# A change to a kernel

A Trainium2 kernel in raw Bass. Each change is traced through the code before it is run; then its result is given, and at the end why.

## The inputs

From the reference program:

~~~python
kernel_name = 'mk_conv_attn_hybrid_d2_conv_nchw128_r2_04ec46'
~~~

The reference program's inputs, by name, type and shape:

~~~text
x: float32 [8, 64, 32, 32]
L0_conv_offset_w: float32 [18, 64, 3, 3]
L0_conv_offset_b: float32 [18]
L0_conv_weight: float32 [64, 64, 3, 3]
L0_conv_bias: float32 [64]
L1_attn_w_q: float32 [1024, 64]
L1_attn_w_k: float32 [1024, 64]
L1_attn_w_v: float32 [1024, 64]
L1_attn_w_o: float32 [64, 1024]
L1_ffn_sigma: float32 [16]
L1_ffn_phi: float32 [2048, 16]
L1_ffn_M_u: float32 [4, 3, 64, 64]
L1_ffn_M_phi_plus: float32 [4, 16, 64, 64]
L1_ffn_M_phi_minus: float32 [4, 16, 64, 64]
L1_ffn_log_weights: float32 [4]
L1_ffn_gumbel: float32 [4]
~~~

## The kernel

This version passes the check below. Parts that the changes do not touch are left out, as marked.

~~~python
from contextlib import ExitStack
import numpy as np
import concourse.bass as bass
from concourse import mybir
F32 = mybir.dt.float32
BF16 = mybir.dt.bfloat16
F32R = mybir.dt.float32r
I32 = mybir.dt.int32
ALU = mybir.AluOpType
ACT = mybir.ActivationFunctionType
AX = mybir.AxisListType
P = 128
B, C, H, W = 8, 64, 32, 32
S = H * W
# ... lines 15 to 18 left out
PIX = HP * HP
NCH = -(-PIX // P)
FRONT = HP + 1
HEADS, E = 16, 64
# ... lines 23 to 25 left out
HB = 512
# ... lines 27 to 31 left out
    def __init__(self, eng, sem, base=0):
        self.eng, self.sem, self.base, self.n = eng, sem, base, 0
# ... lines 34 to 37 left out
def wait_apart(eng, sem, value, apart):
    eng.wait_ge(sem, value)
    eng.sem_inc(apart, 1)
def open_memory(nc, ctx, stage):
    def sb(name, shape, dt=F32):
        return ctx.enter_context(nc.sbuf_tensor(f"{stage}_{name}", shape, dt))
    def ps(name, shape, dt=F32):
        return ctx.enter_context(nc.psum_tensor(f"{stage}_{name}", shape, dt))
    def sem(name):
        return ctx.enter_context(nc.semaphore(f"{stage}_{name}"))
    return sb, ps, sem
def offsets_stage(nc, m, d):
    with ExitStack() as ctx:
        sb, ps, sem = open_memory(nc, ctx, "offsets")
# ... lines 52 to 73 left out
        psO = ps("psO", [P, 2, HB])
        psP = ps("psP", [P, 3, HB])
        psT = ps("psT", [P, HB])
        psA = ps("psA", [P, HB])
# ... lines 78 to 97 left out
        with nc.Block() as block:
            @block.vector
            def _(dve):
# ... lines 101 to 103 left out
                dve.sem_inc(s_pixps, 3)
                dve.sem_inc(s_loop, 1)
                dve.sem_inc(s_offread, 1)
                dve.sem_inc(s_offS, 1)
                dve.sem_inc(s_pixT, 3)
        with nc.Block() as block:
            @block.sync
            def _(sp):
# ... lines 112 to 127 left out
                with sp.Fori(0, G) as g:
                    sp.wait_ge(s_pixT, 3 * g + 3 + 3)
                    for corner in range(4):
                        shift = HP * (corner // 2) + corner % 2
                        rows = d.table[FRONT - shift:FRONT - shift + B * PIX].rearrange(
                            "(g b r) k c -> g b r k c", b=2, r=PIX)
                        for b in range(2):
                            full = (NCH - 1) * P
                            sp.dma_start(
                                rows[g, b, 0:full, corner, :].rearrange("(n p) c -> p n c", p=P),
                                pixT[:, 0:NCH - 1, 64 * b:64 * b + 64]).then_inc(s_table, 16)
                            sp.dma_start(rows[g, b, full:PIX, corner, :],
                                         pixT[0:PIX - full, NCH - 1, 64 * b:64 * b + 64]).then_inc(s_table, 16)
                    sp.wait_ge(s_table, 256 * g + 256)
                    sp.sem_inc(s_loop, 1)
                sp.wait_ge(s_const, 64)
            @block.vector
            def _(dve):
                do = Chain(dve, s_dve)
                dve.wait_ge(s_x, 16 * G)
                for g in range(G):
                    for h in range(2):
                        ins = dve.bn_stats(stats[:, g, h, :], m.X[:, g, h * HB:(h + 1) * HB])
# ... lines 151 to 155 left out
                dve.sem_inc(s_mv, 1)
                dve.wait_ge(s_avg, 1)
                do(dve.tensor_copy(mean[:, :], psA[:, 0:G]))
                do(dve.tensor_tensor(dev[:, :], mv[:, :, 0], mean[:, :], ALU.subtract))
                do(dve.tensor_tensor(dev[:, :], dev[:, :], dev[:, :], ALU.mult))
                do(dve.tensor_tensor(var[:, :], mv[:, :, 1], dev[:, :], ALU.add))
                dve.sem_inc(s_sq, 1)
                dve.wait_ge(s_avg, 2)
                do(dve.tensor_scalar(var[:, :], psA[:, G:2 * G], GN_EPS, None, ALU.add))
                dve.sem_inc(s_sq, 1)
# ... lines 166 to 169 left out
                with dve.Fori(0, G) as g:
                    step = Chain(dve, s_dve, g * N + do.n)
                    dve.wait_ge(s_pixps, 3 * g + 3)
                    dve.tensor_scalar(xpad[:, 1:H + 1, 1:W + 1], m.X[:, g, :].rearrange("p (h w) -> p h w", h=H),
                                      mean[:, bass.ds(g, 1)], rstd[:, bass.ds(g, 1)], ALU.subtract,
# ... lines 175 to 179 left out
                    dve.sem_inc(s_offread, 1)
# ... lines 181 to 186 left out
                    step(dve.tensor_tensor(f_, f_, ab_, ALU.subtract))
                    step(dve.tensor_scalar(f_, f_, float(H - 1), None, ALU.min))
                    step(dve.tensor_tensor(far_, a_, f_, ALU.subtract))
# ... lines 190 to 207 left out
            def _(pe):
# ... lines 209 to 214 left out
                with pe.Fori(0, G) as g:
                    pe.wait_ge(s_xpad, g + 1)
                    pe.wait_ge(s_offS, g + 1)
                    for half in range(2):
                        for tap in range(K2):
                            r, c = H // 2 * half + tap // 3, tap % 3
                            ins = pe.matmul(psO[0:36, half, :], offw[:, tap, :], xpad[:, r:r + H // 2, c:c + W],
# ... lines 222 to 239 left out
            def _(act):
# ... lines 241 to 243 left out
                with act.Fori(0, G) as g:
# ... lines 245 to 248 left out
                    for k, w, n in ((0, 4, P), (1, 4, P), (2, 1, P), (2, 1, PIX - (NCH - 1) * P)):
# ... lines 250 to 254 left out
                        ins = act.activation(pixT[0:n, first:first + w, :].rearrange("p a b -> p (a b)"),
                                             psP[0:n, k, (first % 4) * P:(first % 4 + w) * P], ACT.Copy)
                        if k < 2 or n < P:
                            ins.then_inc(s_pixT, 1)
def deform_stage(nc, m, d):
    with ExitStack() as ctx:
        sb, ps, sem = open_memory(nc, ctx, "deform")
# ... lines 262 to 264 left out
        half = sb("half", [P, K2, 2, C])
# ... lines 266 to 268 left out
        psT = ps("psT", [P, 2, 2, HB])
        psR = ps("psR", [P, 2, HB])
# ... lines 271 to 307 left out
        with nc.Block() as block:
            @block.vector
            def _(dve):
# ... lines 311 to 315 left out
                dve.sem_inc(s_st, 16)
                dve.sem_inc(s_xtst, 16)
                dve.sem_inc(s_gfree[0], 1)
                dve.sem_inc(s_gfree[1], 1)
                dve.sem_inc(s_smpT, 2)
                dve.sem_inc(s_evac, 2)
                dve.sem_inc(s_res, 2)
                dve.sem_inc(s_out, 2)
        with nc.Block() as block:
# ... lines 325 to 359 left out
            def _(dve):
# ... lines 361 to 363 left out
                dve.tensor_tensor(ws[:, 1, :, :], wf[:, :, :], ws[:, 0, :, :].bitcast(F32), ALU.subtract).then_inc(s_wh, 1)
                N = 8
                with dve.Fori(0, G) as g:
                    with dve.Fori(0, NT) as t:
                        for r in range(2):
# ... lines 369 to 374 left out
                            step(dve.tensor_tensor(half[:, :, :, :].rearrange("p k q c -> p k (q c)"),
                                                   gat[:, r, :, 0:2, :].rearrange("p k q c -> p k (q c)"),
                                                   gat[:, r, :, 2:4, :].rearrange("p k q c -> p k (q c)"), ALU.add))
                            dve.sem_inc(s_gfree[r], 1)
                            dve.wait_ge(s_smpT, 2 * it + r + 1)
                            dve.tensor_tensor(smp[:, r, :].rearrange("p (k c) -> p k c", k=K2), half[:, :, 0, :],
                                              half[:, :, 1, :], ALU.add).then_inc(s_smp, 1)
# ... lines 382 to 387 left out
                        dve.sem_inc(s_apart, 1)
# ... lines 389 to 392 left out
                        dve.sem_inc(s_var, 1)
                        dve.wait_ge(s_std, it + 1)
                        step(dve.reciprocal(rstd[:, :], std[:, :]))
                        for r in range(2):
                            ins = dve.tensor_scalar(xn[:, r, :], m.T[:, 2 * g + (r + 1), t, :], mv[:, r, 0:1], rstd[:, r:r + 1],
                                                    ALU.subtract, ALU.mult)
# ... lines 399 to 403 left out
                        dve.tensor_tensor(xt[:, :, C + 1:P], xn[:, :, 1:C], xt[:, :, 1:C].bitcast(F32),
                                          ALU.subtract).then_inc(s_xtl, 1)
                        dve.wait_ge(s_xh, it + 1)
                        dve.tensor_tensor(xT[C:P, :, :], psX[0:C, :, :], xT[0:C, :, :].bitcast(F32),
                                          ALU.subtract).then_inc(s_xT, 1)
# ... lines 409 to 434 left out
            def _(act):
                with act.Fori(0, G) as g:
                    with act.Fori(0, NT) as t:
                        it = g * NT + t
                        act.wait_ge(s_res, 2 * it + 2)
                        act.activation(xs[:, :], m.X[:, g, bass.ds(t * P, P)], ACT.Copy).then_inc(s_xs, 1)
                        for r in range(2):
                            n = it * 2 + r
                            act.wait_ge(s_smpT, n + 3)
                            act.wait_ge(s_res, n + 1)
                            act.activation(smpT[:, r, 0:4, :].rearrange("p k n -> p (k n)"), psT[:, r, 0, :], ACT.Copy)
                            act.activation(smpT[0:C, r, 4, :], psT[0:C, r, 1, 0:P], ACT.Copy).then_inc(s_evac, 1)
                        for r in range(2):
                            n = it * 2 + r
                            act.wait_ge(s_res, n + 3)
                            act.activation(m.T[:, g * 2 + (r + 1), t, :], psR[:, r, 0:C], ACT.Copy).then_inc(s_out, 1)
                        act.wait_ge(s_var, it + 1)
                        act.activation(std[:, :], var[:, :], ACT.Sqrt).then_inc(s_std, 1)
# ... lines 453 to 472 stand in the diff
        [(3, NS - 1, u) for units in UNITS[1] for u in units if u[0] in ("max", "row")]
N_BODY, N_AHEAD = len(ORDER), len(AHEAD)
assert N_BODY % SLOTS == 0
BY_ACT = ("S", "row")
def reads_before(units, n, by_act):
    return sum((u[0] in BY_ACT) == by_act for _, _, u in units[:n])
ACT_AHEAD, DVE_AHEAD = reads_before(AHEAD, N_AHEAD, True), reads_before(AHEAD, N_AHEAD, False)
ACT_BODY, DVE_BODY = reads_before(ORDER, N_BODY, True), reads_before(ORDER, N_BODY, False)
def columns(step):
    tiles = STEPS[step]
    if len(tiles) == 1:
        width = S - P * tiles[0]
        lead = HB - width // 2 if width > HB else 0
        return lead, [(tiles[0], P * tiles[0], lead, lead + width)]
    if tiles[0] > tiles[1]:
        return P, [(tiles[0], S - 2 * P, 0, 2 * P), (tiles[1], P * tiles[1], 2 * P, 2 * P + S - P * tiles[1])]
    first = S - P * tiles[0]
    return 0, [(tiles[0], P * tiles[0], 0, first), (tiles[1], P * tiles[1], first, first + S - P * tiles[1])]
def by_bank(first, end):
    return [(max(first, c), min(end, c + HB)) for c in range(0, S, HB) if max(first, c) < min(end, c + HB)]
def widths(step):
    return sum(S - P * j for j in STEPS[step])
def places(kind):
    return [i for i, (_, _, u) in enumerate(ORDER) if u[0] == kind]
def attention_stage(nc, m, d):
    NIT = B * HEADS // BODY_HEADS
    CB = HEADS // BODY_HEADS
    poff, pstep, ptot = {}, [], 0
    for tiles in STEPS:
        if tiles[0] % 4 == 3:
            ptot += P
        pstep.append(ptot)
        for j in tiles:
            poff[j] = ptot
            ptot += S - P * j
    with ExitStack() as ctx:
        sb, ps, sem = open_memory(nc, ctx, "attention")
        xb = sb("xb", [P, 2, S], F32R)
        wt = sb("wt", [P, 2, 2, 4, P], F32R)
        xt = sb("xt", [P, NT, P], F32R)
        wo = sb("wo", [P, HEADS, E + 1])
        cosT = sb("cosT", [P, S])
        sinT = sb("sinT", [P, S])
        KA = sb("KA", [P, 4, S], F32R)
        QA = sb("QA", [P, 4, S], F32R)
        KB = sb("KB", [P, 4, S], F32R)
        QB = sb("QB", [P, 4, S], F32R)
# ... lines 520 to 525 stand in the diff
        yT = sb("yT", [P, 2, S])
        scaled = sb("scaled", [P, 2, NT, C])
        mx = sb("mx", [P, 2, NT])
        mx_b = sb("mx_b", [P, 2, NT, 2], BF16)
        rec = sb("rec", [P, NT])
        identb = sb("identb", [P, P], BF16)
        mask_f = sb("mask_f", [P, 2, P])
        mask_b = sb("mask_b", [P, 2, P], BF16)
        wvd = yT[0:C, :, :].rearrange("p a (h n) -> p (a h) n", n=P)
        wv = tA[0:C, :, :].rearrange("p a (h n) -> p (a h) n", n=C)
        wod = tB[0:C, :, :].rearrange("p a (h n) -> p (a h) n", n=C)
        pss = ps("pss", [P, SLOTS, S])
        psY = ps("psY", [P, S])
        s_const = sem("const")
        s_init = sem("init")
        s_zero = sem("zero")
        s_ones = sem("ones")
        s_apart = sem("apart")
        s_in = [sem("in0"), sem("in1")]
        s_full = sem("full")
        s_act = sem("act")
        s_dve = sem("dve")
        s_wv = sem("wv")
        s_diff = sem("diff")
        s_wvo = sem("wvo")
        s_xt = [sem("xt0"), sem("xt1")]
        s_pv = sem("pv")
        s_lo = sem("lo")
# ... lines 554 to 561 stand in the diff
        s_y = sem("y")
        with nc.Block() as block:
            @block.sync
            def _(sp):
                sp.dma_start(wv[:, :, :], d.wv).then_inc(s_wv, 16)
                sp.dma_start(wod[:, :, :], d.wo).then_inc(s_wv, 16)
                sp.dma_start(cosT[:, :], d.cos).then_inc(s_const, 16)
                sp.dma_start(sinT[:, :], d.sin).then_inc(s_const, 16)
                sp.dma_start(mask_f[:, :, :], d.masks).then_inc(s_const, 16)
                sp.wait_ge(s_wv, 32)
                sp.wait_ge(s_const, 48)
            @block.tensor
            def _(pe):
                pe.wait_ge(s_diff, 3)
                for h in range(HEADS):
                    ins = pe.matmul(pss[:, 0, C * h:C * h + C], wvd[:, h, :], wod[:, h, :], start=True, stop=True)
                ins.then_inc(s_wvo, 1)
            @block.scalar
            def _(act):
                act.wait_ge(s_init, 2)
                act.wait_ge(s_wvo, 1)
                act.activation(wo[:, :, 0:E], pss[:, 0, :].rearrange("p (h e) -> p h e", h=HEADS), ACT.Copy).then_inc(s_wvo, 1)
            @block.gpsimd
            def _(pool):
                pool.memset(wo[:, :, :], 0.0).then_inc(s_init, 1)
                pool.wait_ge(s_init, 1)
                pool.memset(wo[0:1, :, E:E + 1], 1.0).then_inc(s_init, 1)
# ... lines 589 to 594 left out
            def _(dve):
# ... lines 596 to 598 left out
                for n in range(2):
                    dve.tensor_tensor(wvd[:, :, C * n + 1:C * n + C], wv[:, :, 1:C],
                                      wv[:, :, 0:1].to_broadcast([C, HEADS, C - 1]), ALU.subtract).then_inc(s_diff, 1)
                for t in (QB, KB):
                    dve.memset(t[E:P, 0:4:2, :].bitcast(F32), 0.0)
                    dve.memset(t[0:E, 1:4:2, :].bitcast(F32), 0.0).then_inc(s_zero, 1)
                dve.wait_ge(s_zero, 2)
                dve.memset(KB[E:E + 2, 0:4:2, :].bitcast(F32), 1.0)
                dve.memset(KB[0:2, 1:4:2, :].bitcast(F32), 1.0).then_inc(s_zero, 1)
                dve.tensor_copy(identb[:, :], m.ident[:, :]).then_inc(s_zero, 1)
                dve.wait_ge(s_const, 48)
                dve.tensor_copy(mask_b[:, :, :], mask_f[:, :, :]).then_inc(s_zero, 1)
                dve.sem_inc(s_lo, 2 + NS)
                dve.sem_inc(s_sum, 2)
                dve.sem_inc(s_H, 2)
                dve.sem_inc(s_T, 2)
        with nc.Block() as block:
            @block.sync
            def _(sp):
                def load(r, image, pair):
# ... lines 619 to 631 stand in the diff
                load(0, 0, 0)
# ... lines 633 to 640 stand in the diff
                with sp.Fori(0, B) as b:
# ... lines 642 to 658 stand in the diff
            def _(pe):
                def unit(h, u, slot, it, head=None):
                    kind = u[0]
                    out = pss[:, slot, :]
                    nh = (h + 1) % BODY_HEADS
                    pp = 1 - h // 2
# ... lines 665 to 671 stand in the diff
                                for p0, p1 in by_bank(c0, c1):
                                    pe.matmul(out[:, p0:p1], kt[:, h, P * kt_:P * kt_ + P],
                                              qt[:, h, q0 + p0 - c0:q0 + p1 - c0], start=(a == 0), stop=(a == 1))
                            d0 = c0 + P * kt_ - q0
                            ins = pe.matmul(out[:, d0:d0 + P], identb[:, :], mask_b[:, 1, :], start=False, stop=True,
# ... lines 677 to 684 stand in the diff
                            for p0, p1 in by_bank(first, first + width):
                                p1 = max(p1, p0 + 2 * P)
                                pe.matmul(out[:, p0:p1], QA[:, nh, i * P:(i + 1) * P], KA[:, nh, p0 - first:p1 - first],
                                          start=True, stop=True)
                            first += width
                            ins = pe.matmul(out[:, first - P:first], identb[:, :], mask_b[:, 0, :],
                                            start=False, stop=True, skip_group_check=True)
                    elif kind == "row":
                        pe.wait_ge(s_mx, 2 * BODY_HEADS * it + 2 * h + 4)
                        for i in range(NT):
                            ins = pe.matmul(out[0:2, i * P:(i + 1) * P], mx_b[:, nh % 2, i, :], identb[:, :],
                                            start=True, stop=True)
                    elif kind == "rope":
                        w, c = divmod(u[1], 2)
                        if u[1] == 0:
                            pe.wait_ge(s_in[pp], 32 * (it + 1 + h // 2))
                        for a in range(2):
                            for part in range(2):
                                ins = pe.matmul(out[:, a * HB:(a + 1) * HB], wt[:, pp, part, 2 * (1 - w) + a, :],
                                                xb[:, pp, c * HB:(c + 1) * HB], start=(part == 0), stop=(part == 1))
                    elif kind == "out":
                        project(out, (h - 1) % 2, BODY_HEADS * it + h + 1, head)
                        return
                    ins.then_inc(s_full, 1)
                def project(out, buffer, count, head):
                    pe.wait_ge(s_y, count)
                    for t in range(NT):
                        ins = pe.matmul(out[:, t * P:t * P + E + 1], yT[:, buffer, t * P:(t + 1) * P], wo[:, head, :],
                                        start=True, stop=True)
                    ins.then_inc(s_full, 1)
                keys = [kt_ for tiles in STEPS for kt_ in tiles]
                last_key = [kt_ for kt_ in keys if kt_ < 4][-1], keys[-1]
                def pv(it, h, j, b=None):
# ... lines 718 to 725 stand in the diff
                            for c0, c1 in by_bank(P * kt_, S):
                                c0 = min(c0, c1 - 2 * P)
                                ins = pe.matmul(psY[0:cols, c0:c1], xt[:, kt_, 0:cols], pr[:, q + c0:q + c1],
                                                start=(a == 0 and j == 0),
                                                stop=(a == 1 and kt_ == last_key[c1 // HB - 1]),
                                                skip_group_check=True)
                    ins.then_inc(s_pv, 1)
                def pv_due(it, n, place, b):
                    h, j, _ = ORDER[n]
                    if (j, place) in PV_AT:
                        step = PV_AT[j, place]
                        pv(it, h - (step < 0), step % NS, b)
                for n, (h, _, u) in enumerate(AHEAD):
                    if n >= SLOTS:
                        by_act = AHEAD[n - SLOTS][2][0] in BY_ACT
                        pe.wait_ge(s_act if by_act else s_dve, reads_before(AHEAD, n - SLOTS, by_act) + 1)
                    unit(h, u, n % SLOTS, -1)
                    if u == ("rope", 3):
                        pe.wait_ge(s_xt[0], 16)
                        pe.wait_ge(s_xt[1], 16)
                        for j in range(NS - PV_LAG):
                            pv(0, -1, j)
                with pe.Fori(0, B) as b:
                    with pe.Fori(0, CB) as c:
                        it = b * CB + c
                        for n, (h, j, u) in enumerate(ORDER):
                            pv_due(it, n, "before" if u[0] == "S" else None, b)
# ... lines 753 to 760 left out
                            unit(h, u, (N_AHEAD + n) % SLOTS, it, (BODY_HEADS * c + HEADS - 1) % HEADS if h == 0 else BODY_HEADS * c + (h - 1))
                            pv_due(it, n, "after" if u[0] == "S" else None, b)
                            pv_due(it, n, "end" if n + 1 == N_BODY or ORDER[n + 1][2][0] == "S" else None, b)
                for j in range(NS - PV_LAG, NS):
                    pv(NIT, -1, j)
                pe.wait_ge(s_act, NIT * ACT_BODY + ACT_AHEAD)
                pe.wait_ge(s_dve, NIT * DVE_BODY + DVE_AHEAD)
                project(pss[:, 0, :], 1, BODY_HEADS * NIT + 1, HEADS - 1)
            @block.scalar
            def _(act):
                def leave(it, h):
                    act.wait_ge(s_pv, BODY_HEADS * NS * it + NS * h + 2 * NS)
                    act.activation(yT[:, h % 2, :], psY[:, :], ACT.Copy).then_inc(s_y, 1)
                def unit(h, u, slot, n, it):
                    nh = (h + 1) % BODY_HEADS
                    if u[0] == "S":
                        j = u[1]
                        width = widths(j)
                        lead, _ = columns(j)
                        act.wait_ge(s_full, n + 1)
                        act.wait_ge(s_lo, BODY_HEADS * NS * it + NS * h + j + 1 + NS)
                        act.activation(probs[:, j % 2, 0:width], pss[:, slot, lead:lead + width], ACT.Exp,
                                       scale=float(E) ** -0.5)
                        act.wait_ge(s_pv, BODY_HEADS * NS * it + NS * h + j + 1)
                        act.activation(probs_h[:, pstep[j]:pstep[j] + width], pss[:, slot, lead:lead + width], ACT.Exp,
                                       scale=float(E) ** -0.5).then_inc(s_act, 1)
                    if u[0] == "row":
# ... lines 788 to 803 stand in the diff
                        unit(h, u, (N_AHEAD + n) % SLOTS, it * N_BODY + (N_AHEAD + n), it)
# ... lines 805 to 811 stand in the diff
                def scale_out(slot, buffer, before):
                    out = pss[:, slot, :].rearrange("p (t c) -> p t c", t=NT)
                    dve.reciprocal(rec[:, :], out[:, :, E]).then_inc(s_rec, 1)
                    wait_apart(dve, s_T, before + 1, s_apart)
                    dve.wait_ge(s_rec, before + 1)
                    dve.tensor_tensor(scaled[:, buffer, :, :], out[:, :, 0:E],
                                      rec[:, :].unsqueeze(2).to_broadcast([P, NT, E]), ALU.mult).then_inc(s_dve, 1)
                def unit(h, u, slot, n, R, before=None):
                    nh = (h + 1) % BODY_HEADS
                    if u[0] not in BY_ACT:
                        dve.wait_ge(s_full, n + 1)
                    if u[0] == "max":
                        first = 0
                        for i in u[1:]:
                            ins = dve.tensor_reduce(mx[:, nh % 2, i:i + 1], pss[:, slot, first:first + (i + 1) * P], AX.X,
# ... lines 827 to 829 left out
                    if u[0] == "rope":
                        r = u[1]
                        cols = slice((r % 2) * HB, (r % 2 + 1) * HB)
                        dve.wait_ge(s_sum, R + r + 1)
                        dve.tensor_tensor(tA[:, r % 2, :], pss[:, slot, 0:HB], cosT[:, cols], ALU.mult)
                        dve.tensor_tensor(tB[:, r % 2, :], pss[:, slot, HB:2 * HB], sinT[:, cols],
                                          ALU.mult).then_inc(s_dve, 1)
                    if u[0] == "out":
                        scale_out(slot, h % 2, before)
                def split_maxima(h, seen, before):
                    nh = (h + 1) % BODY_HEADS
                    dve.wait_ge(s_dve, seen)
                    dve.tensor_copy(mx_b[:, nh % 2, :, 0], mx[:, nh % 2, :]).then_inc(s_mx, 1)
                    dve.wait_ge(s_mx, before + 1)
                    dve.tensor_tensor(mx_b[:, nh % 2, :, 1], mx[:, nh % 2, :], mx_b[:, nh % 2, :, 0],
                                      ALU.subtract).then_inc(s_mx, 1)
                for n, (h, _, u) in enumerate(AHEAD):
# ... lines 847 to 849 left out
                with dve.Fori(0, B) as b:
                    with dve.Fori(0, CB) as c:
                        it = b * CB + c
                        for n, (h, j, u) in enumerate(ORDER):
                            unit(h, u, (N_AHEAD + n) % SLOTS, it * N_BODY + (N_AHEAD + n), 8 * it + (4 if h < 2 else 8),
                                 BODY_HEADS * it + h)
                            if u == LAST_MAX[h % 2]:
                                split_maxima(h, it * DVE_BODY + (DVE_AHEAD + MAX_READ[h]), 2 * BODY_HEADS * it + 2 * h + 2)
                            if n + 1 == N_BODY or ORDER[n + 1][2][0] == "S":
                                at = reads_before(ORDER, ORDER.index((h, j, ("S", j))), True) + 1
                                dve.wait_ge(s_act, it * ACT_BODY + (ACT_AHEAD + at))
                                cols = slice(pstep[j], pstep[j] + widths(j))
                                dve.tensor_tensor(probs_l[:, cols], probs[:, j % 2, 0:widths(j)],
                                                  probs_h[:, cols].bitcast(F32), ALU.subtract).then_inc(s_lo, 1)
                dve.wait_ge(s_full, N_AHEAD + N_BODY * NIT + 1)
                scale_out(0, 0, BODY_HEADS * NIT)
            @block.gpsimd
            def _(pool):
# ... lines 868 to 891 stand in the diff
                    wait_apart(pool, s_T, before + 2, s_apart)
                    wait_apart(pool, s_dve, read, s_apart)
# ... lines 894 to 907 stand in the diff
                add_out(NIT * DVE_BODY + (DVE_AHEAD + 1), 0, B, BODY_HEADS * NIT)
def after(h, kind, by_act, back=0):
    n = [i for i, (hh, _, u) in enumerate(ORDER) if hh == h % BODY_HEADS and u[0] == kind][-1]
    return reads_before(ORDER, n + 1, by_act) - ((ACT_BODY if by_act else DVE_BODY) if h < 0 else 0)
ROW_READ = [after(h - 1, "row", True) for h in range(BODY_HEADS)]
MAX_READ = [after(h, "max", False) for h in range(BODY_HEADS)]
SEGMENTS = [(0, 64, 3), (64, 128, 2), (128, 256, 1), (256, 512, 0)]
LN_AT = 8
PHI = HB + 2 * P
def spectral_stage(nc, m, d):
    with ExitStack() as ctx:
        sb, ps, sem = open_memory(nc, ctx, "spectral")
        mix = sb("mix", [P, KF, NSC, 2, 2, C], F32R)
        mixu = sb("mixu", [P, 2, NSC, 3, P])
        sig = sb("sig", [P, KF])
# ... lines 923 to 943 left out
        def norm(dve, g, count):
# ... lines 945 to 949 left out
            dve.sem_inc(s_apart, 1)
# ... lines 951 to 955 left out
            dve.sem_inc(s_var, 1)
            dve.wait_ge(s_std, count + 1)
            step(dve.reciprocal(rstd[:, :, :], std[:, :, :]))
            for t in range(NT):
                for b in range(2):
                    ins = dve.tensor_scalar(un[:, t, b, :], m.T[:, 2 * g + (1 + b), t, :], mv[:, t, b, 0:1],
                                            rstd[:, t, b:b + 1], ALU.subtract, ALU.mult)
# ... lines 963 to 966 left out
        with ExitStack() as pre:
# ... lines 968 to 985 left out
            with nc.Block() as block:
                @block.sync
                def _(sp):
# ... lines 989 to 992 left out
                    for h in range(2):
                        rows = slice(C * h, C * h + C)
                        sp.dma_start(mp[rows], d.mpp).then_inc(s_w, 16)
                        sp.dma_start(mm[rows], d.mpm).then_inc(s_w, 16)
                        sp.dma_start(mu[rows], d.mu).then_inc(s_w, 16)
# ... lines 998 to 1004 left out
                def _(pool):
# ... lines 1006 to 1008 left out
                    for n in range(2 * NSC):
                        i, odd = divmod(n, 2)
                        if n >= 2:
                            pool.wait_ge(s_cum, n - 1)
                        pool.tensor_tensor(part[:, odd], mp[:, i], mm[:, i], ALU.subtract if odd else ALU.add).then_inc(s_part, 1)
                @block.scalar
                def _(act):
# ... lines 1016 to 1022 left out
                    for n in range(2 * NSC):
                        i, odd = divmod(n, 2)
                        act.wait_ge(s_cum, n + 1)
                        act.activation(mix[:, :, i, odd, 0, :], cum[:, odd], ACT.Copy).then_inc(s_mh, 1)
                @block.vector
                def _(dve):
# ... lines 1029 to 1032 left out
                    dve.tensor_tensor(phis[:, 1, :], phif[:, :], phis[:, 0, :].bitcast(F32), ALU.subtract).then_inc(s_phi, 1)
# ... lines 1034 to 1037 left out
                    do(dve.tensor_scalar(lw[:, :], lw[:, :], top[:, 0:1], None, ALU.subtract))
                    dve.sem_inc(s_ex, 1)
# ... lines 1040 to 1046 left out
                    for i in range(NSC):
                        do(dve.tensor_tensor(hard[:, i:i + 1], eq[:, i:i + 1], open_[:, :], ALU.mult))
                        do(dve.tensor_tensor(open_[:, :], open_[:, :], hard[:, i:i + 1], ALU.subtract))
                    do(dve.tensor_tensor(w[:, :], hard[:, :], soft[:, :], ALU.subtract))
# ... lines 1051 to 1053 left out
                    def lower(n):
                        i, odd = divmod(n, 2)
                        dve.wait_ge(s_mh, n + 1)
                        do(dve.tensor_tensor(mix[:, :, i, odd, 1, :], cum[:, odd], mix[:, :, i, odd, 0, :].bitcast(F32),
                                             ALU.subtract))
                    for n in range(2 * NSC):
                        i, odd = divmod(n, 2)
# ... lines 1061 to 1066 left out
                        if odd:
# ... lines 1068 to 1072 left out
                            for h in range(2):
                                rows = slice(C * h, C * h + C)
                                ins = dve.tensor_copy(mixu[rows, h, i, :, 0:C], cumu[rows])
                            do(ins)
                        if n:
                            lower(n - 1)
                    lower(2 * NSC - 1)
# ... lines 1080 to 1082 left out
        up = sb("up", [P, 2, 2, 4, P], F32R)
        tz = sb("tz", [P, 2, 2, 2, P + HB + 1], F32R)
        eo = sb("eo", [P, 2, 2, 2, 2, HB], F32R)
        low = sb("low", [C, 4 * HB])
        fin = sb("fin", [C, 2, HB, 2])
        acc = ps("acc", [P, 4 * HB])
        psE = ps("psE", [P, 4, HB])
# ... lines 1090 to 1094 left out
        s_up = sem("up")
# ... lines 1096 to 1100 left out
        s_low = sem("low")
# ... lines 1102 to 1104 left out
        def segment(c, rows=slice(0, P)):
            lo, hi, _ = SEGMENTS[c]
            return acc[rows, 4 * lo:4 * hi].rearrange("p (a n) -> p a n", a=4)
        with nc.Block() as block:
# ... lines 1109 to 1113 left out
            def _(dve):
                dve.memset(uT[:, 0:2], 0.0).then_inc(s_zero, 1)
                dve.sem_inc(s_full, 8)
                dve.sem_inc(s_lo, 4)
                dve.sem_inc(s_mix, 2)
                dve.sem_inc(s_fin, 1)
                dve.sem_inc(s_out, 16)
        with nc.Block() as block:
            @block.sync
            def _(sp):
                with sp.Fori(0, G) as g:
                    for k in range(KF):
                        sp.wait_ge(s_full, 64 * g + 4 * k + 4)
                        for part in range(2):
                            for odd in range(2):
                                at = ((part * KF + k) * 2 + odd) * PHI + (0 if odd else 1)
                                n = P + HB + odd
# ... lines 1131 to 1144 left out
            def _(pe):
                with pe.Fori(0, G) as g:
                    def conv(k):
                        pe.wait_ge(s_tz[k % 2], 64 * KF // 2 * g + 64 * (k // 2) + 64)
                        for e in range(4):
                            odd, p = e // 2, e % 2
                            pe.wait_ge(s_lo, 64 * g + 4 * k + e + 1)
                            src = p if not odd else 1 - p
                            off = P + (1 if odd and p == 1 else 0)
                            for n, (x, y) in enumerate(((0, 0), (0, 1), (1, 0))):
                                for a in range(4):
                                    first = min(P * a, HB - 2 * P)
                                    lag = off + first - P * a
                                    ins = pe.matmul(psE[:, e, first:HB], up[:, x, src, a, :],
                                                    tz[:, k % 2, y, odd, lag:lag + HB - first],
                                                    start=(n == 0 and a == 0), stop=(n == 2 and a == 3))
                            ins.then_inc(s_full, 1)
                    def mix_in(k):
                        pe.wait_ge(s_lo, 64 * g + 4 * k + 8)
                        for odd in range(2):
                            for c, (lo, hi, scales) in enumerate(SEGMENTS):
                                for p in ((slice(0, 2),) if hi - lo <= P else (slice(0, 1), slice(1, 2))):
# ... lines 1167 to 1185 left out
                    for c, (lo, hi, scales) in enumerate(SEGMENTS):
# ... lines 1187 to 1195 left out
                    for c, (lo, hi, scales) in enumerate(SEGMENTS):
                        for p in range(2):
                            for b in range(2):
                                for t in range(lo // C, hi // C):
                                    pe.matmul(segment(c, slice(0, C))[:, 2 * p + b, C * t - lo:C * t - lo + C],
# ... lines 1201 to 1210 left out
            def _(act):
                with act.Fori(0, G) as g:
                    act.wait_ge(s_uTps, g + 1)
                    act.activation(uT[:, 2:2 + S], psE[:, 0:2, :].rearrange("p a n -> p (a n)"), ACT.Copy).then_inc(s_uT, 1)
                    act.wait_ge(s_upps, g + 1)
                    act.activation(up[:, 0, :, :, :].rearrange("p a b n -> p (a b n)"),
                                   psE[:, 2:4, :].rearrange("p a n -> p (a n)"), ACT.Copy).then_inc(s_up, 1)
                    for k in range(KF):
                        act.wait_ge(s_mix, KF * g + k + 1)
                        for e in range(4):
                            act.wait_ge(s_full, 64 * g + 4 * k + e + 9)
                            for b in range(2):
                                rows = slice(C * b, C * b + C)
                                ins = act.activation(eo[rows, k % 2, e // 2, e % 2, b, :], psE[rows, e, :], ACT.Copy,
                                                     scale=sig[rows, k:k + 1])
# ... lines 1226 to 1229 left out
                    act.activation(low[:, :], acc[C:P, :], ACT.Copy).then_inc(s_low, 1)
            @block.vector
            def _(dve):
                with dve.Fori(0, G) as g:
                    dve.wait_ge(s_up, g + 1)
                    dve.tensor_tensor(up[:, 1, :, :, :].rearrange("p a b n -> p (a b n)"),
                                      psE[:, 2:4, :].rearrange("p a n -> p (a n)"),
                                      up[:, 0, :, :, :].rearrange("p a b n -> p (a b n)").bitcast(F32),
                                      ALU.subtract).then_inc(s_upl, 1)
                    for k in range(KF):
                        for e in range(4):
                            dve.wait_ge(s_hi, 64 * g + 4 * k + e + 1)
                            for b in range(2):
                                rows, other = slice(C * b, C * b + C), slice(C * (1 - b), C * (1 - b) + C)
                                ins = dve.scalar_tensor_tensor(
                                    out=eo[other, k % 2, e // 2, e % 2, b, :], in0=psE[rows, e, :], scalar=sig[rows, k:k + 1],
                                    in1=eo[rows, k % 2, e // 2, e % 2, b, :].bitcast(F32), op0=ALU.mult, op1=ALU.subtract)
# ... lines 1247 to 1249 left out
                    dve.wait_ge(s_low, g + 1)
                    dve.wait_ge(s_out, 16 * g + 16)
                    for c, (lo, hi, _) in enumerate(SEGMENTS):
                        ins = dve.tensor_tensor(
                            fin[:, :, lo:hi, :].rearrange("c b n a -> c a b n"),
                            segment(c, slice(0, C)).rearrange("p (a b) n -> p a b n", a=2),
                            low[:, 4 * lo:4 * hi].rearrange("p (a b n) -> p a b n", a=2, b=2), ALU.add)
                    ins.then_inc(s_fin, 1)
def program(nc, a, out):
# ... lines 1259 to 1267 left out
    d.table = nc.dram_tensor("table", (FRONT + B * PIX, 4, C), F32).ap()
# ... lines 1269 to 1274 left out
        sb, ps, sem = open_memory(nc, ctx, "kept")
# ... lines 1276 to 1286 left out
def constants():
# ... lines 1288 to 1296 left out
    angle = np.power(10000.0, 2.0 * np.arange(E // 2) / E).astype(f)
# ... lines 1298 to 1300 left out
    feat = np.arange(P) % E
# ... lines 1302 to 1313 left out
def layouts(i):
# ... lines 1315 to 1320 left out
    phi = i["L1_ffn_phi"][:S].reshape(HB, 2, KF).transpose(2, 1, 0)
    return dict(
# ... lines 1323 to 1328 left out
        wv=t(wv.reshape(HEADS, E, C).transpose(1, 0, 2)),
        wo=t(i["L1_attn_w_o"].T.reshape(HEADS, E, C).transpose(1, 0, 2)),
# ... lines 1331 to 1345 left out
~~~

## The check

Each version is built for the chip and then run in the instruction-level simulator with its race detector on. The run must end, and the outputs must be finite and agree with the reference within bounds. A version can fail by a data race, a semaphore race, a deadlock, NaN or inf, wrong values, a read of memory that it has not written, or a refusal by the build. The simulator fills memory that was never written with NaN and refuses most reads of bytes that still belong to an earlier tile.

## Change 1, to the kernel above

~~~diff
--- before.py
+++ after.py
@@ -453,20 +453,23 @@
                         act.wait_ge(s_xnT, it + 1)
                         act.wait_ge(s_st, 16 * it + 16)
                         act.activation(xT[0:C, :, :], psX[0:C, :, :], ACT.Copy).then_inc(s_xh, 1)
-STEPS = [(0,), (2,), (3,), (1,), (4, 5), (7, 6)]
+STEPS = [(0,), (7, 6), (1,), (3,), (2,), (4, 5)]
 NS = len(STEPS)
 UNITS = {
-    0: [[("rope", 0)], [("rope", 1), ("max", 5)], [("max", 7), ("rope", 2)], [("rope", 3), ("max", 4, 1), ("max", 0, 6)],
-        [("max", 3, 2)], [("out",), ("row",)]],
-    1: [[("max", 1, 5)], [("max", 7), ("max", 4, 2)], [("max", 3, 0)], [("max", 6)], [("out",), ("row",)], []],
+    0: [[("max", 0, 6), ("rope", 0), ("max", 5, 1), ("rope", 1)], [("rope", 2)], [("max", 3, 2)], [("rope", 3), ("max", 4)],
+        [("max", 7)], [("out",), ("row",)]],
+    1: [[("max", 4, 2)], [("max", 3, 1), ("max", 7)], [], [("max", 5, 0)], [("max", 6)], [("out",), ("row",)]],
 }
 LAST_MAX = [[u for units in UNITS[h] for u in units if u[0] == "max"][-1] for h in range(2)]
 FIRST_MAX = [[u for units in UNITS[h] for u in units if u[0] == "max"][0] for h in range(2)]
+HALF_STEPS = [[j for j, tiles in enumerate(STEPS) if any(t // 4 == half for t in tiles)][::len(STEPS)] +
+              [j for j, tiles in enumerate(STEPS) if any(t // 4 == half for t in tiles)][-1:] for half in range(2)]
 BODY_HEADS = 4
-UPPER_AT = {1: 0, 2: 1, 3: 2, 4: 3}
+UPPER_AT = {0: 0, 2: 1, 3: 2, 4: 3}
 SLOTS = 3
 PV_LAG = 2
-PV_AT = {(0, "end"): -2, (1, "end"): -1, (3, "before"): 0, (4, "before"): 1, (5, "after"): 2, (5, "end"): 3}
+KQ_COPIES = 16 * (2 * 6 + 2 * 4)
+PV_AT = {(0, "before"): -2, (1, "after"): -1, (2, "end"): 0, (4, "before"): 1, (4, "after"): 2, (5, "end"): 3}
 LEAVE_AT = 1
 ORDER = [(h, j, u) for h in range(BODY_HEADS) for j in range(NS) for u in [("S", j)] + UNITS[h % 2][j]]
 AHEAD = [(2, NS - 1, ("rope", r)) for r in range(4)] + \
@@ -520,6 +523,8 @@
         tA = sb("tA", [P, 2, HB])
         tB = sb("tB", [P, 2, HB])
         qk = sb("qk", [P, 2, HB])
+        nat_h = sb("nat_h", [P, 4, HB], F32R)
+        nat_l = sb("nat_l", [P, 4, HB], F32R)
         probs = sb("probs", [P, 2, S])
         probs_h = sb("probs_h", [P, ptot], F32R)
         probs_l = sb("probs_l", [P, ptot], F32R)
@@ -554,8 +559,8 @@
         s_sum = sem("sum")
         s_H = sem("H")
         s_dup = sem("dup")
-        s_L = sem("L")
         s_low = sem("low")
+        s_ql = sem("ql")
         s_rec = sem("rec")
         s_T = sem("T")
         s_mx = sem("mx")
@@ -619,13 +624,24 @@
                     sp.dma_start(xb[:, r, :].bitcast(F32), d.xn[image]).then_inc(s_in[r], 16)
                     sp.dma_start(wt[:, r, :, :, :].rearrange("p s a n -> p (s a n)").bitcast(F32),
                                  d.wsplit[pair].rearrange("p s n -> p (s n)")).then_inc(s_in[r], 16)
-                def copy(pp, w, done):
-                    sp.wait_ge(s_H, done)
+                def copy(pp, r, done):
+                    w, c = divmod(r, 2)
+                    cols = slice(c * HB, (c + 1) * HB)
+                    sp.wait_ge(s_H, done + r + 3)
                     for n in range(2):
                         rows, others = slice(E * n, E * n + E), slice(E * (1 - n), E * (1 - n) + E)
-                        src = (KA, QA)[w][rows, 2 * pp + n, :]
-                        dst = KB[rows, 2 * pp + n, :] if w == 0 else QA[others, 2 * pp + n, :]
-                        sp.dma_start(dst.bitcast(F32), src.bitcast(F32)).then_inc(s_dup, 16)
+                        for dst in ((KA[rows, 2 * pp + n, cols], KB[rows, 2 * pp + n, cols]),
+                                    (QA[rows, 2 * pp + n, cols], QA[others, 2 * pp + n, cols]))[w]:
+                            sp.dma_start(dst.bitcast(F32), nat_h[rows, r, :].bitcast(F32)).then_inc(s_dup, 16)
+                    sp.wait_ge(s_low, done + r + 1)
+                    for n in range(2):
+                        rows, others = slice(E * n, E * n + E), slice(E * (1 - n), E * (1 - n) + E)
+                        if w == 0:
+                            sp.dma_start(KA[others, 2 * pp + n, cols].bitcast(F32),
+                                         nat_l[rows, r, :].bitcast(F32)).then_inc(s_dup, 16)
+                        else:
+                            sp.dma_start(QB[rows, 2 * pp + n, cols].bitcast(F32),
+                                         nat_l[rows, r, :].bitcast(F32)).then_inc(s_ql, 16)
                 def tokens(half, image):
                     tiles = slice(4 * half, 4 * half + 4)
                     sp.dma_start(xt[:, tiles, :].bitcast(F32), d.xt[image, :, tiles, :]).then_inc(s_xt[half], 16)
@@ -633,8 +649,8 @@
                 for half in range(2):
                     tokens(half, 0)
                 load(1, 0, 1)
-                for w in range(2):
-                    copy(0, w, 2 * w + 4)
+                for r in range(4):
+                    copy(0, r, 0)
                 sp.wait_ge(s_full, 4)
                 load(0, 0, 2)
                 rope1, rope0 = [i for i, (_, _, u) in enumerate(ORDER) if u == ("rope", 3)]
@@ -642,17 +658,18 @@
                     with sp.Fori(0, CB) as c:
                         it = b * CB + c
                         for pp, last_rope in ((1, rope1), (0, rope0)):
-                            for w in range(2):
-                                copy(pp, w, 8 * it + (4 * (2 - pp) + 2 * w + 4))
+                            for r in range(4):
+                                copy(pp, r, 8 * it + 4 * (2 - pp))
                             sp.wait_ge(s_full, it * N_BODY + (N_AHEAD + last_rope + 1))
                             cc = c + (2 - pp)
                             load(pp, (b + cc // CB) % B, (cc % CB) * 2 + pp)
                     for half in range(2):
-                        sp.wait_ge(s_pv, BODY_HEADS * NS * CB * b + (BODY_HEADS * NS * CB + NS - 2 + 2 * half))
+                        sp.wait_ge(s_pv, BODY_HEADS * NS * CB * b + (BODY_HEADS * NS * CB + HALF_STEPS[half][1] + 1))
                         tokens(half, (b + 1) % B)
                 sp.wait_ge(s_in[0], 32 * NIT + 64)
                 sp.wait_ge(s_in[1], 32 * NIT + 32)
-                sp.wait_ge(s_dup, 64 * (2 * NIT + 1))
+                sp.wait_ge(s_dup, KQ_COPIES * (2 * NIT + 1))
+                sp.wait_ge(s_ql, 64 * (2 * NIT + 1))
                 for half in range(2):
                     sp.wait_ge(s_xt[half], 16 * B + 16)
             @block.tensor
@@ -665,7 +682,8 @@
                     if kind == "S":
                         j = u[1]
                         if j == 0:
-                            pe.wait_ge(s_L, 4 * (2 * it + h // 2) + 4)
+                            pe.wait_ge(s_dup, KQ_COPIES * (2 * it + h // 2) + KQ_COPIES)
+                            pe.wait_ge(s_ql, 64 * (2 * it + h // 2) + 64)
                             pe.wait_ge(s_act, it * ACT_BODY + (ACT_AHEAD + ROW_READ[h]))
                         for kt_, q0, c0, c1 in columns(j)[1]:
                             for a, (kt, qt) in enumerate(((KA, QA), (KB, QB))):
@@ -677,8 +695,7 @@
                                             skip_group_check=True)
                     elif kind == "max":
                         if u == FIRST_MAX[h % 2]:
-                            pe.wait_ge(s_dup, 64 * (2 * it + (h + 1) // 2) + 64)
-                            pe.wait_ge(s_L, 4 * (2 * it + (h + 1) // 2) + 2)
+                            pe.wait_ge(s_dup, KQ_COPIES * (2 * it + (h + 1) // 2) + KQ_COPIES)
                         first = 0
                         for i in u[1:]:
                             width = (i + 1) * P
@@ -718,8 +735,9 @@
                     pe.wait_ge(s_lo, BODY_HEADS * NS * it + NS * h + j + 3 + NS)
                     if j == 0 and (h >= 0):
                         pe.wait_ge(s_y, BODY_HEADS * it + h + 1)
-                    if h == 0 and STEPS[j][0] in (0, 4):
-                        pe.wait_ge(s_xt[STEPS[j][0] // 4], 16 * b + 16)
+                    for half in range(2):
+                        if h == 0 and j == HALF_STEPS[half][0]:
+                            pe.wait_ge(s_xt[half], 16 * b + 16)
                     for kt_ in STEPS[j]:
                         q = poff[kt_] - P * kt_
                         for a, (cols, pr) in enumerate(((P, probs_h), (C, probs_l))):
@@ -788,16 +806,13 @@
                         row = 0 if nh % 2 else E
                         act.wait_ge(s_full, n + 1)
                         act.activation(QB[row:row + 2, nh, :], pss[0:2, slot, :], ACT.Copy, scale=-1.0).then_inc(s_act, 1)
-                def upper(r, R, pp):
-                    w, c = divmod(r, 2)
-                    dst, cols = (KA, QA)[w], slice(c * HB, (c + 1) * HB)
+                def upper(r, R):
                     act.wait_ge(s_sum, R + r + 3)
-                    act.activation(dst[0:E, 2 * pp, cols], qk[0:E, r % 2, :], ACT.Copy)
-                    act.activation(dst[E:P, 2 * pp + 1, cols], qk[E:P, r % 2, :], ACT.Copy).then_inc(s_H, 1)
+                    act.activation(nat_h[:, r, :], qk[:, r % 2, :], ACT.Copy).then_inc(s_H, 1)
                 for n, (h, _, u) in enumerate(AHEAD):
                     if n in (4, 5):
                         for r in (2 * (n - 4), 2 * (n - 4) + 1):
-                            upper(r, 0, 0)
+                            upper(r, 0)
                     unit(h, u, n % SLOTS, n, -1)
                 with act.Fori(0, NIT) as it:
                     for n, (h, j, u) in enumerate(ORDER):
@@ -805,7 +820,7 @@
                         if u[0] == "S" and j == LEAVE_AT:
                             leave(it, h - 1)
                         if (n + 1 == N_BODY or ORDER[n + 1][2][0] == "S") and h % 2 == 0 and j in UPPER_AT:
-                            upper(UPPER_AT[j], 8 * it + (4 if h == 0 else 8), 1 - h // 2)
+                            upper(UPPER_AT[j], 8 * it + (4 if h == 0 else 8))
                 leave(NIT, -1)
             @block.vector
             def _(dve):
@@ -868,24 +883,17 @@
                 def add(r, read, R):
                     pool.wait_ge(s_dve, read)
                     pool.tensor_tensor(qk[:, r % 2, :], tA[:, r % 2, :], tB[:, r % 2, :], ALU.add).then_inc(s_sum, 1)
-                def lower(r, R, pp):
-                    w, c = divmod(r, 2)
-                    cols = slice(c * HB, (c + 1) * HB)
+                def lower(r, R):
                     pool.wait_ge(s_H, R + r + 3)
                     pool.wait_ge(s_sum, R + min(r + 2, 4) + 2)
-                    for n in range(2):
-                        rows, others = slice(E * n, E * n + E), slice(E * (1 - n), E * (1 - n) + E)
-                        slot = 2 * pp + n
-                        dst, up = (KA[others, slot, cols], KA) if w == 0 else (QB[rows, slot, cols], QA)
-                        pool.tensor_tensor(dst, qk[rows, r % 2, :], up[rows, slot, cols].bitcast(F32),
-                                           ALU.subtract).then_inc(s_low, 1)
-                        pool.wait_ge(s_low, 2 * R + 2 * r + n + 1)
-                    pool.sem_inc(s_L, 1)
-                def pair(reads, R, pp):
+                    pool.tensor_tensor(nat_l[:, r, :], qk[:, r % 2, :], nat_h[:, r, :].bitcast(F32),
+                                       ALU.subtract).then_inc(s_low, 1)
+                    pool.wait_ge(s_low, R + r + 1)
+                def pair(reads, R):
                     add(0, reads[0], R)
                     add(1, reads[1], R)
                     for r in range(4):
-                        lower(r, R, pp)
+                        lower(r, R)
                         if r < 2:
                             add(r + 2, reads[r + 2], R)
                 def add_out(read, buffer, image, before):
@@ -894,14 +902,14 @@
                     t = m.T[:, image, :, :].rearrange("p t c -> p (t c)")
                     pool.tensor_tensor(t, t, scaled[:, buffer, :, :].rearrange("p t c -> p (t c)"),
                                        ALU.add).then_inc(s_T, 1)
-                pair(range(1, 5), 0, 0)
+                pair(range(1, 5), 0)
                 ropes, outs = places("rope"), places("out")
                 with pool.Fori(0, B) as b:
                     with pool.Fori(0, CB) as c:
                         it = b * CB + c
                         for k in range(2):
                             reads = [it * DVE_BODY + (DVE_AHEAD + reads_before(ORDER, n, False) + 1) for n in ropes[4 * k:4 * k + 4]]
-                            pair(reads, 8 * it + (4 if k == 0 else 8), 1 - k)
+                            pair(reads, 8 * it + (4 if k == 0 else 8))
                             for h in (2 * k, 2 * k + 1):
                                 add_out(it * DVE_BODY + (DVE_AHEAD + reads_before(ORDER, outs[h], False) + 1), h % 2,
                                         b + (c + CB - 1) // CB if h == 0 else b + 1, BODY_HEADS * it + h)
~~~

### Trace

1. The hunks in order.
   - STEPS, UNITS, UPPER_AT and PV_AT are reordered. HALF_STEPS and KQ_COPIES are new.
   - SBUF gains `nat_h` and `nat_l`, each [P,4,HB] F32R. Semaphore `s_L` becomes `s_ql`.
   - SP `copy` works per rope quarter r, with new sources and counts. The `tokens` waits use HALF_STEPS.
   - PE waits: S and max units wait on `s_dup`/`s_ql`, and pv waits on `s_xt` through HALF_STEPS.
   - ACT `upper` writes `nat_h`. Pool `lower` writes `nat_l`, with one `s_low` increment per r.

2. Do the counts still fit the slots? Even heads have 6 S + 11 units = 17 and odd heads 6 + 7 = 13, so ORDER has 60 entries and 60 % 3 = 0. AHEAD has 4 ropes + 5 max + 1 row = 10. Both parities cover row tiles 0 to 7. Max widths in P: (0,6)=8, (5,1)=8, (3,2)=7, (4)=5, (7)=8; (4,2)=8, (3,1)=6, (5,0)=7, (6)=7. The widened piece of (5,0) starts at 768 and ends at 1024, still inside the slot. In (4,2), tile 4's spill to column 768 is rewritten by tile 2 from 640 with `start=True`. The mask matmul of each tile precedes the next tile's start in that bank, so the zero region clears nothing still needed. This closes.

3. Probability layout. pstep = 0, 1152, 1536, 2560, 3200, 3968 and ptot = 4864. The old order also gives 4864. Tiles 7 and 3 read 128 columns early through `c0 = min(c0, c1 - 2 * P)`: tile 7 reads 1024..1152 and tile 3 reads 2432..2560, exactly the pads of `if tiles[0] % 4 == 3`. The initial fill of `probs_h`/`probs_l` stands in lines left out. In pv only tile 0 has `start`, over both banks. last_key = (2, 5), the final keys of the two halves.

4. Does the pv schedule hang? With k = 24it+6h+j, pv needs `s_lo` ≥ k+9, which is what the initial 8 plus k+1 lowers give. ACT step k needs pv k-6 (`s_pv` ≥ k+1). S0 needs step 0 of the last head, issued at (2,"end"). S3 needs step 3, at (5,"end"). S4 needs step 4, at (0,"before"). S5 needs step 5, at (1,"after"). All are earlier on PE. `leave` at j=1 waits for pv step 5, issued at (1,"after"), and pv 0 at (2,"end") waits for `s_y` from that leave. No cycle.

5. HALF_STEPS: half 0 has steps 0,2,3,4, giving [0,4]; half 1 has 1,5, giving [1,5]. After step j of the image's last head, `s_pv` = 24·CB(b+1)+j+1, so the reload waits are +5 and +6, as coded. The final image meets them through the closing `pv(NIT, -1, j)` for j = 4, 5. New tiles are waited for at h==0, j 0 and 1. SP stalls there only until (1,"after") of the next image's head 0, which needs copies already issued.

6. Copy counts. For w=0 there are 4 high and 2 low DMAs on `s_dup`; for w=1, 4 high on `s_dup` and 2 on `s_ql`. A pair totals 2·6+2·4 = 20 DMAs, 320, and 4 on `s_ql`, 64. Both match the constants. Max reads only QA and KA, whose every half is on `s_dup`. S0 waits for both semaphores before QB is read. Head 3 in AHEAD with it=-1 waits for 320, the first pair.

7. Can DMAs of the next pair help meet an earlier wait? DMA completions are unordered between engines, as the Trainium skill's DMA page warns. The next pair's copy needs `s_H`, hence `s_sum`, DVE's rope read and PE's rope 0. In ORDER rope 0 of head 0 or 2 follows that head's S0, which has waited for the whole previous pair on both semaphores. So no later DMA of these sets is in flight at the wait.

8. The same chain answers whether `upper` overwrites `nat_h[:, r]` under a DMA. ACT waits `s_sum` ≥ R+r+3, derived from PE after its full `s_dup` wait. `nat_l` follows through `s_H`, with `s_ql` also waited. KA, QA, KB and QB of slots 2,3 were last read by PE before rope 0 of head 0; the TensorE page says matmuls complete in program order, so the rope's `s_full` covers them. Slots 0,1 have the same cover at head 2.

9. Pool and ACT, first trip. Adds 0 and 1 bring `s_sum` to 4; upper(0) needs 3 and gives `s_H`=3; lower(0) needs `s_H` 3, `s_sum` 4 and gives `s_low`=1; SP needs `s_low` ≥ 1. r=3: `s_H` 6, `s_sum` 6, `s_low` 4. In the body, upper runs at j=0,2,3,4 and ropes at j=0,0,1,3, so add(2) (rope at j=1) precedes upper(2) at j=3 and add(3) precedes upper(3) at j=4. qk[1] is rewritten by add(3) only after lower(1), itself after upper(1). No deadlock.

10. Values: KA holds kh on its rows and kl on the others, QA holds qh on both, KB kh, and QB ql plus the -max rows. This is the earlier split. DMA slices are [64,512] on both sides, and partition moves happen in dim 0. The ones rows of KB (E.. for even heads, 0.. for odd) lie outside the copied rows. The S0 row wait for head 0 at it=0 becomes ACT_AHEAD + 0 = 1, covering the AHEAD row.

11. Space, as +16 KiB is not small. Printed attention tensors: 98368 through QB; +12288 tA/tB/qk; +16384 nat; +8192 probs; +38912 probs_h/probs_l; +8192 yT; +4096 scaled; +1952 small = 188384 bytes. The kept T, if nine images, adds 18432, and ident 512: 207328, under about 208 KiB. If X (16384, with four groups) is kept too the sum is 223712, past 208 KiB but under 224. The kept allocations are left out, so whether X is alive here is not shown. The total cannot be formed and stays the open point.

12. Weighing: no ordering, count or value fault was found. The riskiest new access is `act.activation(nat_h[:, r, :], ...)` over bytes read by DMA, closed by PE's `s_dup`/`s_ql` waits at j == 0 before rope 0. The remaining doubt is a build refusal over SBUF space. A pass is forecast.

Verdict before the run: it passes the check (chance of passing: 70 in 100).

### Result

The version passed the check.

## Why change 1 passed

A near version failed with a data race:

~~~text
RaceCondition: Single-core race (core 0)
WRITE(attention_xt) without proper synchronization with prior op READ(attention_xt) which is PE instruction #2592, but this WRITE is only synchronized with PE instructions through #2590. The current op is SDMA packets on HWDGE queue of SP (qSPDynamicHW) engines 0,1,2,3,4,5,6,7,8,9,10,11,12,13,14,15 (#398 on engine 0).
Prior Instruction I-1344 :  PE Matmult out=[dt.float32@attention_psY_set+512:[[1024, 128], [1, 512]]] in=[dt.float32r@attention_probs_h_set+3456:[[4864, 128], [1, 512]], dt.float32r@attention_xt_set+256:[[1024, 128], [1, 128]]] start_tensor_calc=False stop_tensor_calc=False tile_size=(128, 128) tile_position=(0, 0) 
[cut]
~~~

From that version to this one:

~~~diff
--- before.py
+++ after.py
@@ -463,4 +463,6 @@
 LAST_MAX = [[u for units in UNITS[h] for u in units if u[0] == "max"][-1] for h in range(2)]
 FIRST_MAX = [[u for units in UNITS[h] for u in units if u[0] == "max"][0] for h in range(2)]
+HALF_STEPS = [[j for j, tiles in enumerate(STEPS) if any(t // 4 == half for t in tiles)][::len(STEPS)] +
+              [j for j, tiles in enumerate(STEPS) if any(t // 4 == half for t in tiles)][-1:] for half in range(2)]
 BODY_HEADS = 4
 UPPER_AT = {0: 0, 2: 1, 3: 2, 4: 3}
@@ -663,5 +665,5 @@
                             load(pp, (b + cc // CB) % B, (cc % CB) * 2 + pp)
                     for half in range(2):
-                        sp.wait_ge(s_pv, BODY_HEADS * NS * CB * b + (BODY_HEADS * NS * CB + NS - 2 + 2 * half))
+                        sp.wait_ge(s_pv, BODY_HEADS * NS * CB * b + (BODY_HEADS * NS * CB + HALF_STEPS[half][1] + 1))
                         tokens(half, (b + 1) % B)
                 sp.wait_ge(s_in[0], 32 * NIT + 64)
@@ -734,6 +736,7 @@
                     if j == 0 and (h >= 0):
                         pe.wait_ge(s_y, BODY_HEADS * it + h + 1)
-                    if h == 0 and STEPS[j][0] in (0, 4):
-                        pe.wait_ge(s_xt[STEPS[j][0] // 4], 16 * b + 16)
+                    for half in range(2):
+                        if h == 0 and j == HALF_STEPS[half][0]:
+                            pe.wait_ge(s_xt[half], 16 * b + 16)
                     for kt_ in STEPS[j]:
                         q = poff[kt_] - P * kt_
~~~

The easiest break was the reload of `xt`: the new STEPS change which step last reads half 0 (3 before, 4 now) and which step first reads half 1 (4 before, 1 now). Half 0 (tiles 0 to 3) now has steps 0, 2, 3, 4, and half 1 has steps 1 and 5. `HALF_STEPS` is therefore [0, 4] and [1, 5].

On PE, `s_pv` passes 24·CB·(b+1)+j+1 when step j of the image's last head is done. SP's `HALF_STEPS[half][1] + 1` asks for +5 and +6, after each half's last read.

The near version kept `NS - 2 + 2 * half`, so +4 for half 0, which covers only steps 0 to 3. Its message fits exactly. The read `attention_xt_set+256` is tile 2, and `attention_probs_h_set+3456` is poff 3200 + 512 - 256, the upper bank of step 4. The SP write was ordered only through #2590, the read is #2592.

That old line also stood in the passing kernel. There `(4, 5), (7, 6)` came last, so half 0 ended at step 3 and +4 was right.

The near version's `STEPS[j][0] in (0, 4)` was likely a second fault (it ran in that version, but the message shown does not report it): step 1 begins with tile 7, so half 1 was first waited for at step 5. The present code waits at `j == HALF_STEPS[half][0]`.

The rule, that a buffer's overwrite must wait for its last read, comes from the message and the code.

On a chip. No chip run of this version is shown, and a pass in the simulator leaves that open.

The trace in hindsight. The forecast was right. Step 5 decided it: it derived [0,4] and [1,5], matched the reload waits to +5 and +6, and placed the new-tile waits at steps 0 and 1. Recounted, the 60 ORDER entries, the pstep list up to 3968 with ptot 4864, 320 and 64 semaphore counts, and 188384 bytes all stand. Step 11 left space open because the kept allocations are left out; the result settles that the build accepts it. Step 3 rested on left-out lines for the initial fill of `probs_h`/`probs_l`; the pass is consistent with the pads being filled.

To carry over. When a change reorders the steps that read a buffer reloaded in halves, recompute the first and last reading step of each half, and check both the consumer's wait for new data and the loader's wait before overwriting against them.
